# A change to a kernel

A Trainium2 kernel in raw Bass. Each change is traced through the code before it is run; then its result is given, and at the end why.

## The inputs

From the reference program:

~~~python
kernel_name = 'mk_seq_postln_d2_jaxref_r8_c25c16'
~~~

The reference program's inputs, by name, type and shape:

~~~text
L0_attn_x: float32 [8, 256, 128]
L0_attn_Wqkv: float32 [128, 384]
L0_attn_bqkv: float32 [384]
L0_attn_Wproj: float32 [128, 128]
L0_attn_bproj: float32 [128]
L0_ffn_W_exp: float32 [128, 512]
L0_ffn_b_exp: float32 [512]
L0_ffn_up_weights: float32 [9, 256, 2, 2]
L0_ffn_up_bias: float32 [512]
L0_ffn_down_weights: float32 [9, 256, 2, 2]
L0_ffn_W_con: float32 [512, 128]
L0_ffn_b_con: float32 [128]
L0_ffn_down_bias: float32 [128]
L1_attn_Wqa: float32 [128, 64]
L1_attn_Wqb: float32 [64, 128]
L1_attn_Wkva: float32 [128, 32]
L1_attn_Wkvb: float32 [32, 64]
L1_attn_Wout: float32 [128, 128]
L1_attn_bout: float32 [128]
L1_ffn_w_gate: int32 [384, 128]
L1_ffn_w_up: int32 [384, 128]
L1_ffn_w_down: int32 [128, 384]
~~~

## The kernel

This version passes the check below. Parts that the changes do not touch are left out, as marked.

~~~python
import numpy as np
import concourse.bass as bass
from concourse import mybir
from contextlib import ExitStack
NB = 8
T = 256
W = 128
P = 128
H = 16
D = W // H
TOK = NB * T
NT = TOK // P
QT = T // P
HU = 512
HC = HU // P
LOW = 7
HS = 384
SC = HS // P
DEQUANT = float(np.float32(1.0 / 127.0))
QLORA, KVLORA, KVH = 64, 32, 4
FT = 512
NF = TOK // FT
FS = FT // P
EPS = 1e-5
SCALE = float(D) ** -0.5
MASKED = -1e30
BATCHES = 2 * NB
HEADS = BATCHES * H
QUADS = HEADS // 4
STRIPS, GROUPS, STRIP = 4, 4, 32
PARTS, SPREADS = 2, 6
QK_RING, V_RING, E_RING, LN_RING, BANKS = 2, 3, 4, 3, 8
VCOL, VPAD, BLOCK = 32, 264, 32
FAC = 2 ** (LOW + 1) - 2
QUAD, LEAD = 4, 12
AT_MT, HURRY = (-4, 4), BATCHES - 2
AT_QK, AT_QK1, AT_ROPE, AT_HIGH, AT_LOW, AT_SPREAD, AT_CAST = (-44, -36), -48, -36, -32, -28, -24, (-16, -12)
AT_UP0, AT_GELU, AT_DN0, AT_LN0, AT_XT0 = (52, 52, 56, 56), 60, (64, 68), 72, 76
FFN1 = {b: ((40, 40, 48), 64, 68) for b in range(NB, BATCHES)}
FFN1.update({BATCHES - 4: ((40, 40, 52), 60, 68), BATCHES - 3: ((40, 44, 52), 60, 64),
             BATCHES - 2: ((36, 40, 40), 52, 56), BATCHES - 1: ((32, 32, 32), 40, 44)})
SHARED = range(NB, BATCHES - 4)
LATE_GATES = {(BATCHES - 3, 2): HEADS + 4, (BATCHES - 2, 0): HEADS + 8, (BATCHES - 2, 1): HEADS + 12, (BATCHES - 2, 2): HEADS + 12}
BXU, BXD, TURN, JOIN, BV, XB_AT, WF_AT, LATE = (4, 8), 16, 36, 36, 4, 16, 40, 0
AT_XB, AT_XB0 = 36, 88
FINAL = HEADS + 36
STEPS = range(0, FINAL, QUAD)
def batch_at(g, offset, layers=(0, 1)):
    b, rest = divmod(g - offset, H)
    return b if rest == 0 and 0 <= b < BATCHES and b // NB in layers else None
def attention_at(g, offset):
    for b in range(BATCHES):
        if g == H * b + offset + (QUAD if NB <= b < HURRY else 0):
            return b
    return None
def turned_at(g):
    for b in range(BATCHES):
        late = b % 2 == 0 if b < NB else b < BATCHES - 1
        if g == H * b + (AT_LN if b == BATCHES - 1 else AT_XT + QUAD if late else AT_XT):
            return b
    return None
def products_at(g):
    for b in range(BATCHES):
        first = 8 if b < NB and b % 2 == 0 else 12
        if g == H * b + first:
            return 2 * b
    b = attention_at(g, 16)
    return None if b is None else 2 * b + 1
AT_NORM, AT_PROJ, AT_LN, AT_XT = 20, 24, 28, 32
def projected_at(g):
    if g == 0:
        return 2
    for b in range(3, BATCHES):
        if g == H * b + (AT_QK[b % 2] if b < NB else AT_QK1):
            return b
    return None
def values_at(g):
    for b in range(1, BATCHES):
        if g == H * b - (4 if b <= NB else 8):
            return b
    return None
def ups_at(g):
    return [(b, c) for b in FFN1 for c in range(SC) if g == H * b + FFN1[b][0][c]]
def ffn1_at(g, i):
    for b in FFN1:
        if g == H * b + FFN1[b][i]:
            return b
    return None
def shared(i):
    return i // SC + NB in SHARED
def half_at(g, offsets):
    for t in range(2):
        if (b := batch_at(g, offsets[t])) is not None:
            return 2 * b + t
    return None
def order_of(m):
    return QUAD * (m // QUAD) + (m + 2) % QUAD + 1
def tile_at(g, offset):
    n, rest = divmod(g - offset, 2 * H)
    return n if rest == 0 and 0 <= n < NF else None
def block_kernel(nc, x_nat, x_t, wfirst, bfirst, wqk0, wv0, bqk0, bv0, wproj, bproj, u0, d0, fac_u, fac_d, bfw, bup, bcon, bdown,
                 wqa_t, wqb, wkva_t, wkvb, wout, bout, rope_c, rope_s, wi_all, const, causal, out):
    F32, F32R, I32 = mybir.dt.float32, mybir.dt.float32r, mybir.dt.int32
    ALU = mybir.AluOpType
    ACT = mybir.ActivationFunctionType
    AX = mybir.AxisListType
    ctx = ExitStack()
    with ctx:
        def sb(name, shape, dt=F32):
            return ctx.enter_context(nc.sbuf_tensor(name, shape, dt))
        def sem(name):
            return ctx.enter_context(nc.semaphore(name))
        wfirst_sb = sb("wfirst_sb", [P, GROUPS, 2, W])
        bfirst_sb = sb("bfirst_sb", [P, GROUPS, 2])
        wqk_sb = sb("wqk_sb", [P, 2, W])
        bqk_sb = sb("bqk_sb", [P, 2])
        wv_sb = sb("wv_sb", [P, W])
        bv_sb = sb("bv_sb", [P, 1])
        bv_all = sb("bv_all", [P, W])
        wproj_sb = sb("wproj_sb", [P, W])
        bproj_sb = sb("bproj_sb", [P, W])
        u_sb = sb("u_sb", [P, HC, W + 1])
        d_sb = sb("d_sb", [P, HC, W])
        up = [sb(f"up{i}", [P, HC, W + 1]) for i in range(2)]
        down = sb("down", [P, HC, W])
        own = sb("own", [P, HC, W + 1])
        other = sb("other", [P, HC, W + 1])
        room_a, room_c = sb("room_a", [P, 2 * GROUPS * T]), sb("room_c", [P, 4 * HC * FAC])
        def part(room, first, shape):
            size = int(np.prod(shape))
            names = "abcd"[:len(shape)]
            return room[:, first:first + size].rearrange(f"p ({' '.join(names)}) -> p {' '.join(names)}", **dict(zip(names, shape)))
        facs = [part(room_c, i * HC * FAC, [HC, FAC]) for i in range(2)]
        path = [part(room_c, (2 + i) * HC * FAC, [HC, FAC]) for i in range(2)]
        bfw_sb = sb("bfw_sb", [P, 2, 2, 2, HC])
        bup_sb = sb("bup_sb", [P, HC])
        bhid = sb("bhid", [P, HC])
        bcon_sb = sb("bcon_sb", [P, W])
        bdown_sb = sb("bdown_sb", [P, W])
        wup = sb("wup", [P, HU])
        wqa_sb = sb("wqa_sb", [QLORA, W])
        wqb_sb = sb("wqb_sb", [QLORA, W])
        wkva_sb = sb("wkva_sb", [KVLORA, W])
        wkvb_sb = sb("wkvb_sb", [KVLORA, 2 * W])
        wl1 = sb("wl1", [P, 3, W])
        wout_sb = sb("wout_sb", [P, W])
        bout_sb = sb("bout_sb", [P, W])
# ... lines 148 to 164 left out
        QK = sb("QK", [P, QK_RING, GROUPS, 2, T], F32R)
        V = sb("V", [P, V_RING, 4, VPAD])
# ... lines 167 to 171 left out
        E = sb("E", [P, E_RING, 4, 2 * T])
# ... lines 173 to 185 left out
        banks = [ctx.enter_context(nc.psum_tensor(f"bank{i}", [P, 512], F32)) for i in range(BANKS)]
# ... lines 187 to 191 left out
        idle_ready, first_ps, first_out, first_keys = sem("idle_ready"), sem("first_ps"), sem("first_out"), sem("first_keys")
        path_ready = [sem(f"path_ready{i}") for i in range(2)]
        mid_ready = sem("mid_ready")
        bx_ps, bx_out, bd_ps, bd_out = sem("bx_ps"), sem("bx_out"), sem("bd_ps"), sem("bd_out")
        up_ready, wup_ps, wup_ready, bhid_ready = sem("up_ready"), sem("wup_ps"), sem("wup_ready"), sem("bhid_ready")
        wl1_ps, wl1_ready, wf_ready = sem("wl1_ps"), sem("wl1_ready"), sem("wf_ready")
        pool_chain, dve_chain, act_chain = sem("pool_chain"), sem("dve_chain"), sem("act_chain")
        A = {n: sem(f"a_{n}") for n in (
            "qk_ps", "qk_out", "y_out", "rotated", "high_ready", "low_ready", "qk_ready", "v_ps", "v_ready", "sm_ps", "max_done", "mx_ready", "mt_ps", "mt_ready",
            "st_ps", "exp_done", "masked", "pv_ps", "turned", "rec_ready", "at_ready", "att_ready", "proj_ps",
            "res_done", "var_ready", "ln_ready", "xt_ps", "xt_ready", "xb_ready")}
        F0 = {n: sem(f"f0_{n}") for n in (
            "up_ps", "pre_ready", "hid_ready", "down_ps", "res_done", "var_ready", "ln_ready", "xt_ps", "xt_ready", "xb_ready")}
        F1 = {n: sem(f"f1_{n}") for n in (
            "up_ps", "th_ready", "gated", "product", "hid_ready", "down_ps", "res_done", "var_ready", "ln_ready")}
        spread_in = sem("spread_in")
        const_ready, mxp_clean = sem("const_ready"), sem("mxp_clean")
        swapped = [sem(f"swapped{i}") for i in range(2)]
        stored = [sem(f"stored{i}") for i in range(2)]
        def hidden_done(i):
            return (F1["product"], i + 1) if shared(i) else (F1["hid_ready"], i + 1 - SC * len(SHARED))
        def gate_done(i):
            return (F1["gated"], i + 1) if shared(i) else hidden_done(i)
        g_bank = {}
        block = ctx.enter_context(nc.Block())
        def over_partitions(vec):
            return vec.rearrange("(a n) -> a n", a=1).broadcast_to([P, W])
        def layer(b):
            return b // NB
        def place(m):
            b, h = divmod(m, H)
            return b, h // STRIPS, h % STRIPS
        @block.sync
        def _(sp):
            sp.dma_start(xt[:, 0:T], x_t[:, 0:T]).then_inc(ld["x0"], 16)
            sp.dma_start(wqk_sb[:, :, :], wqk0).then_inc(ld["qk"], 16)
            sp.dma_start(bqk_sb[:, :], bqk0).then_inc(ld["qk"], 16)
            sp.dma_start(xt[:, T:2 * T], x_t[:, T:2 * T]).then_inc(ld["x1"], 16)
            sp.dma_start(const_sb[:, :, :], const).then_inc(ld["id"], 16)
            sp.dma_start(xt[:, 2 * T:TOK], x_t[:, 2 * T:TOK]).then_inc(ld["x"], 16)
            sp.dma_start(wv_sb[:, :], wv0).then_inc(ld["v"], 16)
            loads = [(ld["up"], facs[0][:, :, :], fac_u), (ld["up"], u_sb[:, :, :], u0),
                     (ld["bv"], wproj_sb[:, :], wproj), (ld["bv"], bproj_sb[:, :], over_partitions(bproj)), (ld["bvc"], bv_sb[:, :], bv0)]
            for loaded, dst, src in loads:
                sp.dma_start(dst, src).then_inc(loaded, 16)
            late = [(ld["xb"], xb[:, :, :], x_nat)]
            late += [(ld["next"], dst[:, :], over_partitions(src))
                     for dst, src in ((bcon_sb, bcon), (bdown_sb, bdown), (bout_sb, bout))]
            late += [(ld["next"], wout_sb[:, :], wout)]
            late += [(ld["l1"], dst[:, :], src)
                     for dst, src in ((wqa_sb, wqa_t), (wqb_sb, wqb), (wkva_sb, wkva_t), (wkvb_sb, wkvb))]
            late += [(ld["rope"], ropec_sb[:, :, :], rope_c), (ld["rope"], ropes_sb[:, :, :], rope_s),
                     (ld["rope"], mask_sb[:, :], causal), (ld["gate"], wi[:, :, :], wi_all)]
            def spread(b):
                sp.wait_ge(A["low_ready"], b)
                if b > 1:
                    sp.wait_ge(A["qk_ready"], 2 * (b - 1))
                for t in range(PARTS):
                    sp.dma_start(spread_qk[3 * t:P:4, :, :, :], parts[:, b % 2, t, :, :]).then_inc(spread_in, 16)
                for t in range(PARTS):
                    for s in range(2):
                        sp.dma_start(spread_qk[1 + t:P:4, :, s, :], parts[:, b % 2, (s + t) % 2, s, :]).then_inc(spread_in, 16)
            spread(1)
            for loaded, dst, src in ((ld["bf"], bfw_sb[:, :, :, :, :], bfw), (ld["bf"], d_sb[:, :, :], d0),
                                     (ld["bf"], facs[1][:, :, :], fac_d), (ld["bf"], bup_sb[:, :], bup)):
                sp.dma_start(dst, src).then_inc(loaded, 16)
            for g in STEPS:
                if (b := batch_at(g, AT_SPREAD)) is not None and b >= 2:
                    spread(b)
                if (b := projected_at(g - QUAD)) is not None and layer(b) == 1:
                    sp.wait_ge(A["y_out"], b - NB + 1)
                    if b > NB:
                        sp.wait_ge(A["rotated"], b - NB)
                    for lo in range(0, P, STRIP // 2):
                        hi = lo ^ STRIP // 2
                        sp.dma_start(rs[lo:lo + STRIP // 2, :, :], ry[hi:hi + STRIP // 2, :, :]).then_inc(swapped[b % 2], 16)
                i = (g - LATE) // 2
                for loaded, dst, src in late[i:i + 2]:
                    sp.dma_start(dst, src).then_inc(loaded, 16)
                if (b := ffn1_at(g - QUAD, 2)) is not None:
                    i = b - NB
                    sp.wait_ge(F1["ln_ready"], i + 1)
                    done = N1["ln"][:, i % 2, :, :] if b < BATCHES - 1 else NL["ln"][:, 0, :, :]
                    sp.dma_start(out[:, i * QT:(i + 1) * QT, :], done).then_inc(stored[i % 2], 16)
            for i in range(2):
                sp.wait_ge(stored[i], 16 * NB // 2)
        @block.tensor
        def _(pe):
            last_reader = {}
            claimed = [0]
            def take(i, task, semaphore, value):
                if i in last_reader:
                    pe.wait_ge(*last_reader[i])
                last_reader[i] = (semaphore, value)
                g_bank[task] = banks[i]
                return banks[i]
            def claim(task, semaphore, value, g=0):
                i = claimed[0]
                claimed[0] += 1
                if g >= HEADS:
                    return take(i % BANKS, task, semaphore, value)
                assert i < QUAD
                if g + LEAD >= HEADS:
                    return take(QUAD + i, task, semaphore, value)
                if tile_at(g - QUAD, AT_GELU) is None:
                    i = ((0, 2, 3, 1) if g < NB * H else (2, 3, 0, 1))[i]
                return take(QUAD * (g // QUAD % 2) + i, task, semaphore, value)
            def max_scores(m, c):
                b, r, j = place(m)
                rows = slice(STRIP * j, STRIP * (j + 1))
                both = whole[rows, r, :, :] if b == 0 else QK[rows, b % QK_RING, r, :, :]
                if layer(b) == 0:
                    cols, keys = slice(c * T, (c + 1) * T), slice(0, T)
                else:
                    cols, keys = (slice(T, T + P), slice(0, P)) if c == 0 else (slice(0, T), slice(0, T))
                ins = nc.tensor.matmul(g_bank["max", m][:, cols], both[:, 0, c * P:(c + 1) * P], both[:, 1, keys], start=True, stop=True)
                if c == 0:
                    ins.then_inc(A["sm_ps"], 1)
            def exp_scores(m, c):
                b, r, j = place(m)
                rows = slice(STRIP * j, STRIP * (j + 1))
                both = whole[rows, r, :, :] if b == 0 else QK[rows, b % QK_RING, r, :, :]
                q0 = c * P if layer(b) == 1 else 0
                nc.tensor.matmul(g_bank["exp", m][:, c * T:(c + 1) * T - q0], both[:, 1, c * P:(c + 1) * P], both[:, 0, q0:T],
                                 start=(c == 0), stop=False)
            def less_maximum(m):
                b, r, j = place(m)
                rows = slice(STRIP * j, STRIP * (j + 1))
                ones, most = const_r[rows, 1 + r % 2, :], mt[rows, m // 8 % 2, :]
                if layer(b) == 0:
                    ins = nc.tensor.matmul(g_bank["exp", m][:, :].rearrange("p (c t) -> p c t", c=2), ones,
                                           most.unsqueeze(1).broadcast_to([STRIP, 2, T]), start=False, stop=True)
                else:
                    for c in range(2):
                        ins = nc.tensor.matmul(g_bank["exp", m][:, c * T:(c + 1) * T - c * P], ones, most[:, c * P:T],
                                               start=False, stop=(c == 1))
                ins.then_inc(A["st_ps"], 1)
            def banks_for_maxima(maxima, i):
                for m in maxima:
                    take(i % BANKS, ("max", m), A["max_done"], order_of(m))
                    i += 1
                for m in maxima:
                    b, r, j = place(m)
                    if b == 0 and m % QUAD == 2:
                        pe.wait_ge(first_out, 2 * r + 1)
                        if r == 0:
                            pe.wait_ge(first_keys, 1)
                    elif b and m % 8 == 2:
                        pe.wait_ge(A["qk_ready"], 2 * (b - 1) + m % H // 8 + 1)
            def banks_for_exps(exps, i):
                for m in exps:
                    take(i % BANKS, ("exp", m), A["exp_done"], m + 1)
                    i += 1
            def maxima_at_first(maxima, at):
                banks_for_maxima(maxima, at)
                for c in (1, 0):
                    for m in maxima:
                        max_scores(m, c)
            def first_exp_scores():
                banks_for_exps((0, 1), 2)
                for c in range(2):
                    for m in (0, 1):
                        exp_scores(m, c)
            def step_scores(g, at):
                ahead = range(g + LEAD, g + LEAD + QUAD)
                def come_off():
                    if g % 8 == 0:
                        pe.wait_ge(A["mt_ready"], g // 8 + 1)
                    for m in (g, g + 1):
                        less_maximum(m)
                if g == 0:
                    come_off()
                    banks_for_maxima(ahead[2:], at)
                    for c in (1, 0):
                        for m in ahead[2:]:
                            max_scores(m, c)
                else:
                    banks_for_maxima(ahead[2:], at)
                    banks_for_exps((g, g + 1), at + 2)
                    for long in range(2):
                        for m in ahead[2:]:
                            max_scores(m, 1 - long)
                        for m in (g, g + 1):
                            exp_scores(m, long)
                    come_off()
                banks_for_exps((g + 2, g + 3), at + QUAD + 2)
                for c in range(2):
                    for m in (g + 2, g + 3):
                        exp_scores(m, c)
                for m in (g + 2, g + 3):
                    less_maximum(m)
                banks_for_maxima(ahead[:2], at + QUAD)
                for c in (1, 0):
                    for m in ahead[:2]:
                        max_scores(m, c)
            def last_scores(g):
                banks_for_exps(range(g, g + QUAD), 0)
                if g % 8 == 0:
                    pe.wait_ge(A["mt_ready"], g // 8 + 1)
                for long in range(2):
                    for m in range(g, g + QUAD):
                        exp_scores(m, long)
                for m in range(g, g + QUAD):
                    less_maximum(m)
            def project_group(r, i):
                bank = take(i, ("first", r), first_out, 2 * r + 1)
                if r == 0:
                    keys = take(i + 1, "keys", first_keys, 1)
                    pe.wait_ge(ld["x0"], 16)
                    pe.wait_ge(ld["first"], 32)
                elif r == 1:
                    pe.wait_ge(ld["groups"], 16)
                for s in range(2):
                    to = keys if r == 0 and s == 1 else bank
                    ins = nc.tensor.matmul(to[:, s * T:(s + 1) * T], wfirst_sb[:, r, s, :], xt[:, 0:T], start=True, stop=True)
                ins.then_inc(first_ps, 1)
            def turn_maxima(n, bank):
                pe.wait_ge(A["mx_ready"], n + 1)
                if n == 0:
                    pe.wait_ge(const_ready, 1)
                for q in range(QT):
                    ins = nc.tensor.matmul(bank[:, q * P:(q + 1) * P], mxp[:, n % 2, q, :], const_r[:, 0, :], start=True, stop=True)
                ins.then_inc(A["mt_ps"], 1)
            def project(b, bank):
                if layer(b) == 0:
                    if b == 1:
                        pe.wait_ge(ld["x1"], 16)
# ... lines 419 to 421 left out
                elif b % 2 == 0:
                    pe.wait_ge(F0["xt_ready"], (b - NB) // 2 + 1)
                    if b == NB:
                        pe.wait_ge(wl1_ready, 1)
                w = wqk_sb if layer(b) == 0 else wl1
                for s in range(2):
                    ins = nc.tensor.matmul(bank[:, s * T:(s + 1) * T], w[:, s, :], xt[:, (b % NB) * T:(b % NB + 1) * T], start=True, stop=True)
                ins.then_inc(A["qk_ps"], 1)
            def project_values(b, bank):
                if b == 0:
                    pe.wait_ge(ld["v"], 16)
                x0 = (b % NB) * T
                for k in range(QT):
                    ins = nc.tensor.matmul(bank[:, k * P:(k + 1) * P], xt[:, x0 + k * P:x0 + (k + 1) * P],
                                           wv_sb[:, :] if layer(b) == 0 else wl1[:, 2, :], start=True, stop=True)
                ins.then_inc(A["v_ps"], 1)
            def turn_tokens(b, g):
                bank = claim(("xt", b), A["xt_ready"], b + 1, g)
                pe.wait_ge(A["ln_ready"], b + 1)
                for q in range(QT):
                    ins = nc.tensor.transpose(bank[:, q * P:(q + 1) * P], NA["ln"][:, b % LN_RING, q, :], id32[:, :])
                ins.then_inc(A["xt_ps"], 1)
            def project_out(b, g):
                bank = claim(("proj", b), A["res_done"], b + 1, g)
                pe.wait_ge(A["att_ready"], b + 1)
                if b == 0:
                    pe.wait_ge(ld["bv"], 32)
                elif b == NB:
                    pe.wait_ge(ld["next"], 64)
                for q in range(QT):
                    ins = nc.tensor.matmul(bank[:, q * P:(q + 1) * P], att[:, q * P:(q + 1) * P],
                                           (wproj_sb if layer(b) == 0 else wout_sb)[:, :], start=True, stop=True)
                ins.then_inc(A["proj_ps"], 1)
            pe.wait_ge(idle_ready, 1)
# ... lines 456 to 471 left out
            for g in STEPS:
# ... lines 473 to 478 left out
                if (b := projected_at(g)) is not None:
                    semaphore, value = (A["qk_out"], 2 * b) if layer(b) == 0 else (A["y_out"], b - NB + 1)
                    project(b, claim(("qk", b), semaphore, value, g))
                if (b := turned_at(g)) is not None and b < BATCHES - 1:
                    turn_tokens(b, g)
                if attention_at(g, AT_PROJ) == BATCHES - 1:
# ... lines 485 to 511 left out
                if (b := ffn1_at(g, 1)) is not None:
# ... lines 513 to 515 left out
                    for q in range(QT):
                        for c in range(SC):
                            if q == 0 and c == SC - 1 and b == BATCHES - 1:
                                pe.wait_ge(*hidden_done(SC * i + SC - 1))
                            ins = nc.tensor.matmul(bank[:, q * W:(q + 1) * W], hid1[:, i % 2, c, q * P:(q + 1) * P],
                                                   wf[:, 2, c * W:(c + 1) * W], start=(c == 0), stop=(c == SC - 1))
                    ins.then_inc(F1["down_ps"], 1)
                if turned_at(g) == BATCHES - 1:
                    turn_tokens(BATCHES - 1, g)
                if (b := attention_at(g, AT_PROJ)) is not None and b < BATCHES - 1:
                    project_out(b, g)
                if (b := values_at(g)) is not None:
                    project_values(b, claim(("v", b), A["v_ready"], b + 1, g))
                if (n := half_at(g, AT_MT)):
                    turn_maxima(n, claim(("mt", n), A["mt_ready"], n + 1, g))
                if (n := products_at(g)) is not None:
                    b, t = divmod(n, 2)
                    bank = claim(("pv", n), A["turned"], n + 1, g)
                    if layer(b) == 0:
                        pe.wait_ge(A["exp_done"], 8 * (n + 1))
                    else:
# ... lines 537 to 539 left out
                    for e in range(2):
                        if e == 1 and n == 2 * BATCHES - 1:
                            pe.wait_ge(A["masked"], 4 * (n - 2 * NB + 1))
                        for k in range(QT):
                            q0 = k * P if layer(b) == 1 else 0
                            for j in range(STRIPS):
                                col = VPAD * 2 * k + 256 * e + VCOL * (STRIPS * t + j)
                                values = V[:, b % V_RING, :, :].rearrange("p x c -> p (x c)")[:, col:col + VCOL]
                                ins = nc.tensor.matmul(bank[VCOL * j:VCOL * (j + 1), q0:T], values,
                                                       E[:, (2 * n + e) % E_RING, j, k * T:(k + 1) * T - q0],
                                                       start=(e == 0 and k == 0), stop=(e == 1 and k == QT - 1))
                    ins.then_inc(A["pv_ps"], 1)
                for half_tile in range(2):
# ... lines 553 to 561 left out
                                ins = nc.tensor.matmul(bank[:, i * W:(i + 1) * W], hid0[:, c, s * P:(s + 1) * P], down[:, c, :],
                                                       start=(c == 0), stop=(c == HC - 1))
                        ins.then_inc(F0["down_ps"], 1)
                if g == BV:
                    bank = claim("bv", bproj_ready, 1, g)
                    pe.wait_ge(bv_ready, 1)
                    pe.wait_ge(ld["bv"], 32)
                    nc.tensor.matmul(bank[:, 0:W], bv_all[:, :], wproj_sb[:, :], start=True, stop=True).then_inc(bv_ps, 1)
                if g == JOIN:
                    bank = claim("join", wl1_ready, 1, g)
                    pe.wait_ge(ld["l1"], 64)
                    nc.tensor.matmul(bank[:, 0:W], wqa_sb[:, :], wqb_sb[:, :], start=True, stop=True)
                    nc.tensor.matmul(bank[:, W:3 * W], wkva_sb[:, :], wkvb_sb[:, :], start=True, stop=True).then_inc(wl1_ps, 1)
                for i in range(2):
                    if g == BXU[i]:
                        bank = claim(("bxu", i), bx_out, i + 1, g)
                        pe.wait_ge(path_ready[0], 1)
                        for c in range(2):
                            ins = nc.tensor.matmul(bank[:, c * (W + 1):(c + 1) * (W + 1)], path[0][:, 2 * i + c, FAC - P:FAC],
                                                   u_sb[:, 2 * i + c, :], start=True, stop=True)
                        ins.then_inc(bx_ps, 1)
                if g == BXD:
                    bank = claim("bxd", bd_out, 1, g)
                    pe.wait_ge(path_ready[1], 1)
                    pe.wait_ge(mid_ready, 2)
                    for c in range(HC):
                        ins = nc.tensor.matmul(bank[:, c * W:(c + 1) * W], path[1][:, c, FAC - P:FAC], d_sb[:, c, :],
                                               start=True, stop=True)
                    ins.then_inc(bd_ps, 1)
                if g == TURN:
                    bank = claim("turn", wup_ready, 1, g)
                    pe.wait_ge(up_ready, 2)
                    for c in range(HC):
                        ins = nc.tensor.transpose(bank[:, c * P:(c + 1) * P], up[0][:, c, 0:W], id32[:, :])
                    ins.then_inc(wup_ps, 1)
        @block.scalar
        def _(act):
            act.dma_start(wfirst_sb[:, 0, :, :], wfirst[:, 0, :, :]).then_inc(ld["first"], 16)
            act.dma_start(bfirst_sb[:, :, :], bfirst).then_inc(ld["first"], 16)
            act.dma_start(wfirst_sb[:, 1:GROUPS, :, :], wfirst[:, 1:GROUPS, :, :]).then_inc(ld["groups"], 16)
            act.wait_ge(half_ready, 1)
            act.activation(warm[:, :], half[:, 0:1], ACT.Exp).then_inc(act_chain, 1)
            def copy_group(r):
                act.wait_ge(first_ps, r + 1)
                if r == 0:
                    act.wait_ge(ld["first"], 32)
                for s in range(1 if r == 0 else 2):
                    act.activation(whole[:, r, s, :], g_bank["first", r][:, s * T:(s + 1) * T], ACT.Identity,
                                   bias=bfirst_sb[:, r, s:s + 1]).then_inc(first_out, 1)
            def copy_maxima(n):
                act.wait_ge(A["mt_ps"], n + 1)
                if n >= 2:
                    act.wait_ge(A["st_ps"], 8 * (n - 1))
                act.activation(mt[:, n % 2, :], g_bank["mt", n][:, 0:T], ACT.Copy).then_inc(A["mt_ready"], 1)
            def copy_projection(b):
                act.wait_ge(A["qk_ps"], b)
                if layer(b) == 0:
                    if b > 1:
                        act.wait_ge(A["low_ready"], b - 1)
                    elif b == 1:
                        act.wait_ge(ld["qk"], 32)
                    for s in range(2):
                        act.activation(qk[:, s, :], g_bank["qk", b][:, s * T:(s + 1) * T], ACT.Identity,
                                       bias=bqk_sb[:, s:s + 1]).then_inc(A["qk_out"], 1)
                else:
                    if b > NB:
                        act.wait_ge(A["rotated"], b - NB)
                    act.activation(ry[:, :, :], g_bank["qk", b][:, :].rearrange("p (s t) -> p s t", s=2), ACT.Copy)\
                        .then_inc(A["y_out"], 1)
            def high_parts(b):
                if layer(b) == 0:
                    act.wait_ge(A["qk_out"], 2 * b)
                else:
                    act.wait_ge(A["rotated"], b - NB + 1)
                if b > 2:
                    act.wait_ge(A["qk_ready"], 2 * (b - 2))
                act.activation(parts[:, b % 2, 0, :, :].bitcast(F32R), qk[:, :, :], ACT.Copy).then_inc(A["high_ready"], 1)
            def copy_values(b):
                act.wait_ge(A["v_ps"], b + 1)
                if b >= V_RING:
                    act.wait_ge(A["pv_ps"], 2 * (b - V_RING + 1))
                elif b == 0:
                    act.wait_ge(v_clean, 3)
                values = V[:, b % V_RING, :, 0:256].rearrange("p x (s c) -> p x s c", c=VCOL)[:, :, :, 0:D]
                act.activation(values, g_bank["v", b][:, 0:T].rearrange("p (x s d) -> p x s d", x=4, d=D), ACT.Copy)\
                    .then_inc(A["v_ready"], 1)
            copy_group(0)
            copy_projection(1)
            high_parts(1)
            copy_group(1)
            copy_group(2)
            act.wait_ge(ld["id"], 16)
            act.activation(const_r[:, :, :], const_sb[:, :, :], ACT.Copy).then_inc(const_ready, 1)
            copy_group(3)
            copy_values(0)
            copy_maxima(0)
            for g in STEPS:
                for m in range(g, min(g + QUAD, HEADS)):
                    a, j = divmod(m, QUAD)
                    act.wait_ge(A["st_ps"], m + 1)
                    if a >= E_RING:
                        act.wait_ge(A["pv_ps"], (a - E_RING) // 2 + 1)
                    n = 2 * T if layer(m // H) == 0 else T + P
                    act.activation(E[:, a % E_RING, j, 0:n], g_bank["exp", m][:, 0:n], ACT.Exp, scale=SCALE)\
                        .then_inc(A["exp_done"], 1)
                if (n := half_at(g, AT_CAST)) is not None and layer(n // 2) == 1:
                    b, t = divmod(n, 2)
                    act.wait_ge(spread_in, 16 * SPREADS * b)
                    act.wait_ge(A["st_ps"], H * (b - QK_RING) + 8 * (t + 1))
                    act.activation(QK[:, b % QK_RING, 2 * t:2 * t + 2, :, :], spread_qk[:, 2 * t:2 * t + 2, :, :], ACT.Copy).then_inc(A["qk_ready"], 1)
                if (b := projected_at(g)) is not None:
                    copy_projection(b)
                if (b := turned_at(g)) is not None:
                    act.wait_ge(A["xt_ps"], b + 1)
                    x0 = (b % NB) * T
                    act.activation(xt[:, x0:x0 + T], g_bank["xt", b][:, 0:T], ACT.Copy).then_inc(A["xt_ready"], 1)
                if (n := tile_at(g, AT_XT0)) is not None:
                    act.wait_ge(F0["xt_ps"], n + 1)
                    act.activation(xt[:, n * FT:(n + 1) * FT], g_bank["xt0", n][:, :], ACT.Copy).then_inc(F0["xt_ready"], 1)
                for c in range(HC):
                    if (n := tile_at(g, AT_UP0[c])) is not None:
                        if n == 0 and c == 0:
                            act.wait_ge(bhid_ready, 1)
                        if n and c == 0:
                            act.wait_ge(F0["down_ps"], 2 * n)
                        act.wait_ge(F0["up_ps"], HC * n + c + 1)
                        act.activation(hid0[:, c, :], g_bank["up0", n, c][:, :], ACT.Identity, bias=bhid[:, c:c + 1]).then_inc(F0["pre_ready"], 1)
                for b, c in ups_at(g):
                    i = SC * (b - NB) + c
                    act.wait_ge(F1["up_ps"], i + 1)
                    if shared(i):
                        if c == 0 and b >= NB + 2:
                            act.wait_ge(F1["down_ps"], b - NB - 1)
                        act.activation(hid1[:, b % 2, c, :], g_bank["up1", b - NB, c][:, T:2 * T], ACT.Copy)
                    if i >= 2:
                        act.wait_ge(*gate_done(i - 2))
                    act.activation(th[:, i % 2, :], g_bank["up1", b - NB, c][:, 0:T], ACT.Tanh, scale=0.5)\
                        .then_inc(F1["th_ready"], 1)
                if (b := values_at(g)) is not None:
                    copy_values(b)
                if (n := half_at(g, AT_MT)):
                    copy_maxima(n)
                if (b := projected_at(g)) is not None and layer(b) == 0:
                    high_parts(b)
                if (b := batch_at(g, AT_HIGH, (1,))) is not None:
                    high_parts(b)
                if (n := tile_at(g, AT_GELU)) is not None:
                    act.wait_ge(F0["pre_ready"], HC * (n + 1))
                    act.activation(hid0[:, :, :], hid0[:, :, :], ACT.Gelu).then_inc(F0["hid_ready"], 1)
                if g == JOIN:
                    act.wait_ge(wl1_ps, 1)
                    act.activation(wl1[:, :, :], g_bank["join"][:, 0:3 * W].rearrange("p (s w) -> p s w", s=3), ACT.Copy)\
                        .then_inc(wl1_ready, 1)
                for i in range(2):
                    if g == BXU[i]:
                        act.wait_ge(bx_ps, i + 1)
                        act.activation(up[0][:, 2 * i:2 * i + 2, :],
                                       g_bank["bxu", i][:, 0:2 * (W + 1)].rearrange("p (c w) -> p c w", c=2), ACT.Copy).then_inc(bx_out, 1)
                if g == BXD:
                    act.wait_ge(bd_ps, 1)
                    act.activation(down[:, :, :], g_bank["bxd"][:, :].rearrange("p (c w) -> p c w", c=HC), ACT.Copy).then_inc(bd_out, 1)
                if g == TURN:
                    act.wait_ge(wup_ps, 1)
                    act.activation(wup[:, :], g_bank["turn"][:, :], ACT.Copy).then_inc(wup_ready, 1)
        @block.vector
        def _(dve):
            links = [0]
            def link(ins):
                links[0] += 1
                ins.then_inc(dve_chain, 1)
                dve.wait_ge(dve_chain, links[0])
            def statistics(N, first, n, var_ready):
                for s in range(first, first + n):
                    ins = nc.vector.bn_stats(N["stats"][:, s, :], N["r"][:, s, :])
                link(ins)
                for s in range(first, first + n):
                    ins = nc.vector.bn_aggr(N["mv"][:, s, :], N["stats"][:, s, :])
                ins.then_inc(var_ready, 1)
            nc.vector.memset(idle[:, :], 0.0).then_inc(idle_ready, 1)
            def normalise_last(N, parity, ln_ready):
                for s in range(QT):
                    ins = nc.vector.tensor_scalar(N["ln"][:, parity, s, :], N["r"][:, s, :], N["mv"][:, s, 0:1],
                                                  N["rstd"][:, s:s + 1], ALU.subtract, ALU.mult)
                ins.then_inc(ln_ready, 1)
            nc.vector.memset(V[:, :, :, :], 0.0).then_inc(v_clean, 1)
            dve.wait_ge(v_clean, 1)
            for e in range(2):
                for x in range(2):
                    ones = V[:, :, 2 * x + e, :][:, :, 16 - 7 * e:16 - 7 * e + 8 * VCOL - 15]
                    ins = nc.vector.memset(ones[:, :, 0:8 * VCOL - 15:VCOL], 1.0)
                ins.then_inc(v_clean, 1)
            def maximum(m):
                b, r, j = place(m)
                n = m // 8
                i = 2 * j + r % 2
                at = order_of(m)
                dve.wait_ge(A["sm_ps"], at)
                bank = g_bank["max", m]
                if layer(b) == 0:
                    ins = nc.vector.tensor_reduce(mx[:, n % 2, :, i], bank[:, :].rearrange("p (q k) -> p q k", q=QT),
                                                  AX.X, ALU.max, negate=True)
                else:
                    if at == NB * H + 1:
                        dve.wait_ge(ld["rope"], 48)
                    if at >= NB * H + 3:
                        dve.wait_ge(A["max_done"], at - 2)
                    for q, lo, hi in ((1, 0, T), (0, T, T + P)):
                        ins = nc.vector.tensor_tensor_reduce(
                            out=masked_s[:, at % 2, lo:hi], in0=bank[:, lo:hi], in1=mask_sb[:, T + lo - hi:T], scale=-1.0,
                            scalar=3.0e38, op0=ALU.add, op1=ALU.min, accum_out=mx[:, n % 2, q, i:i + 1])
                ins.then_inc(A["max_done"], 1)
            def part_maxima(n):
                dve.wait_ge(A["max_done"], 8 * (n + 1))
                if n >= 2:
                    dve.wait_ge(A["mt_ps"], n - 1)
                elif n == 0:
                    dve.wait_ge(mxp_clean, 1)
                found = mx[:, n % 2, :, :].rearrange("p q (j r) -> p q j r", r=2)
                high, low = [mxp[:, n % 2, :, :].rearrange("p q (j c) -> p q j c", c=STRIP)[:, :, :, i:2 * PARTS:PARTS] for i in range(PARTS)]
                link(nc.vector.tensor_copy(high, found))
                nc.vector.tensor_tensor(low, found, high.bitcast(F32), ALU.subtract).then_inc(A["mx_ready"], 1)
            def gate(b, c):
# ... lines 784 to 793 left out
                link(ins)
                if c == 0 and b >= NB + 2:
                    dve.wait_ge(F1["down_ps"], b - NB - 1)
                nc.vector.tensor_tensor(hid1[:, b % 2, c, :], bank[:, T:2 * T], gated[:, i % 2, :], ALU.mult)\
                    .then_inc(F1["hid_ready"], 1)
            def step_statistics(g):
                if (b := attention_at(g, AT_PROJ)) is not None:
                    dve.wait_ge(A["res_done"], b + 1)
                    statistics(NA, 0, QT, A["var_ready"])
                for half_tile in range(2):
                    if (n := tile_at(g, AT_DN0[half_tile])) is not None:
                        i = 2 * n + half_tile
                        dve.wait_ge(F0["res_done"], i + 1)
                        statistics(N0, 2 * half_tile, 2, F0["var_ready"])
# ... lines 808 to 815 left out
            for g in STEPS:
# ... lines 817 to 821 left out
                for m in (g + LEAD, g + LEAD + 1):
                    if g + LEAD < HEADS:
                        maximum(m)
                if g + LEAD < HEADS and (g + LEAD) % 8 == QUAD:
                    part_maxima((g + LEAD) // 8)
                if g == H * (BATCHES - 1) + AT_LN:
# ... lines 828 to 835 left out
                if (b := ffn1_at(g, 1)) is not None:
                    i = b - NB
                    dve.wait_ge(F1["down_ps"], i + 1)
                    dve.wait_ge(A["ln_ready"], b + 1)
                    if i and b < BATCHES - 1:
                        dve.wait_ge(F1["ln_ready"], i)
                    nc.vector.tensor_tensor((N1 if b < BATCHES - 1 else NL)["r"][:, :, :], g_bank["dn1", i][:, 0:T].rearrange("p (q w) -> p q w", q=QT),
                                            NA["ln"][:, b % LN_RING, :, :], ALU.add).then_inc(F1["res_done"], 1)
                if (b := attention_at(g, AT_PROJ)) is not None:
                    dve.wait_ge(A["proj_ps"], b + 1)
                    if layer(b) == 0 and b % 2 == 0:
                        dve.wait_ge(xb0_ready, b // 2 + 1)
                    if layer(b) == 1 and b % 2 == 0:
                        dve.wait_ge(F0["xb_ready"], (b - NB) // 2 + 1)
                    if b:
# ... lines 851 to 905 left out
        def _(pool):
            links = [0]
            def link(ins):
                links[0] += 1
                ins.then_inc(pool_chain, 1)
                pool.wait_ge(pool_chain, links[0])
            def inverse(N, n):
                link(nc.gpsimd.tensor_scalar(N["ve"][:, :], N["mv"][:, :, 1], 1.0, EPS, ALU.mult, ALU.add))
                return nc.gpsimd.tensor_tensor(N["rstd"][:, :], N["ve"][:, :], half[:, 0:n], ALU.pow)
            def normalise(N, n, parity, ln_ready):
                nc.gpsimd.tensor_scalar(N["nm"][:, :], N["mv"][:, :, 0], -1.0, 0.0, ALU.mult, ALU.add)
                link(inverse(N, n))
                for s in range(n):
                    ins = nc.gpsimd.tensor_scalar(N["ln"][:, parity, s, :], N["r"][:, s, :], N["nm"][:, s:s + 1],
                                                  N["rstd"][:, s:s + 1], ALU.add, ALU.mult)
                ins.then_inc(ln_ready, 1)
# ... lines 922 to 934 left out
            def mix(src, dst, c, stage, n, done):
                def weight(i, chunks=slice(0, HC)):
                    w = bfw_sb[:, c, stage, i, chunks].unsqueeze(2)
                    return w.broadcast_to([P, w.shape[1], n])
                nc.gpsimd.tensor_tensor(own[:, :, 0:n], src, weight(0), ALU.mult)
                pairs = (slice(0, HC, 2), slice(1, HC, 2)) if stage == 0 else (slice(0, 2), slice(2, HC))
                for here, there in (pairs, pairs[::-1]):
                    ins = nc.gpsimd.tensor_tensor(other[:, here, 0:n], src[:, there], weight(1, here), ALU.mult)
                link(ins)
                ins = nc.gpsimd.tensor_tensor(dst, own[:, :, 0:n], other[:, :, 0:n], ALU.add)
                ins.then_inc(done, 1)
            nc.gpsimd.memset(half[:, :], -0.5).then_inc(half_ready, 1)
            nc.gpsimd.memset(mxp[:, :, :, :].bitcast(F32), 0.0).then_inc(mxp_clean, 1)
            def low_parts(b):
                pool.wait_ge(A["high_ready"], b)
                nc.gpsimd.tensor_tensor(parts[:, b % 2, 1, :, :], qk[:, :, :], parts[:, b % 2, 0, :, :], ALU.subtract)\
                    .then_inc(A["low_ready"], 1)
# ... lines 952 to 954 left out
            for g in STEPS:
                if (n := half_at(g, AT_CAST)) is not None and 1 <= n // 2 < NB:
                    b, t = divmod(n, 2)
                    pool.wait_ge(spread_in, 16 * SPREADS * b)
# ... lines 959 to 977 left out
                if g == H * (BATCHES - 1) + AT_LN:
                    pool.wait_ge(A["var_ready"], BATCHES)
                    inverse(NA, QT).then_inc(last_ready, 1)
                if (b := ffn1_at(g, 2)) is not None and b >= HURRY:
                    pool.wait_ge(F1["var_ready"], b - NB + 1)
                    inverse(N1 if b < BATCHES - 1 else NL, QT).then_inc(last_ready, 1)
                for b, c in ups_at(g - QUAD):
                    i = SC * (b - NB) + c
                    if shared(i):
                        pool.wait_ge(F1["gated"], i + 1)
                        nc.gpsimd.tensor_tensor(hid1[:, b % 2, c, :], hid1[:, b % 2, c, :], gated[:, i % 2, :], ALU.mult)\
                            .then_inc(F1["product"], 1)
                if (b := attention_at(g, AT_LN)) is not None and b < BATCHES - 1:
                    if b == 0:
                        pool.wait_ge(half_ready, 1)
# ... lines 993 to 1010 left out
                if (n := tile_at(g, AT_XB0)) is not None:
                    pool.wait_ge(F0["ln_ready"], n + 1)
                    nc.gpsimd.tensor_tensor(xb[:, FS * n:FS * (n + 1), :], N0["ln"][:, n % 2, :, :],
                                            bout_sb[:, :].unsqueeze(1).broadcast_to([P, FS, W]), ALU.add).then_inc(F0["xb_ready"], 1)
                if (b := ffn1_at(g, 2)) is not None and b < HURRY:
                    i = b - NB
                    pool.wait_ge(F1["var_ready"], i + 1)
                    if i >= 2:
                        pool.wait_ge(stored[i % 2], 16 * (i // 2))
                    normalise(N1, QT, i % 2, F1["ln_ready"])
                if (b := batch_at(g, AT_ROPE, (1,))) is not None:
                    if b == NB:
                        pool.wait_ge(ld["rope"], 48)
# ... lines 1024 to 1027 left out
                    nc.gpsimd.tensor_tensor(qk[:, :, :], ry[:, :, :], rs[:, :, :], ALU.add).then_inc(A["rotated"], 1)
                if (b := batch_at(g, AT_LOW)) is not None and b > 1:
                    low_parts(b)
                if (n := tile_at(g, XB_AT)) is not None:
# ... lines 1032 to 1061 left out
def _features():
    j, d, g = np.meshgrid(np.arange(STRIPS), np.concatenate([np.arange(0, D, 2), np.arange(1, D, 2)]), np.arange(GROUPS), indexing="ij")
    return d.ravel(), (STRIPS * g + j).ravel()
def _value_order():
    e, s, j, d = (x.ravel() for x in np.meshgrid(np.arange(2), np.arange(2), np.arange(STRIPS), np.arange(D), indexing="ij"))
    j2, s2, e2, d2 = (x.ravel() for x in np.meshgrid(np.arange(STRIPS), np.arange(2), np.arange(2), np.arange(D), indexing="ij"))
    return (8 * s + 4 * e + j, d), (8 * s2 + 4 * e2 + j2) * D + d2
# ... lines 1069 to 1098 left out
def _pair_layout(up_weights, down_weights):
    f = np.arange(HU)
    out = np.empty((HU, 2, 2, 2), np.float32)
    for i in range(2):
        s = LOW + i
        k, j = (f >> (s + 1) << s) + f % (1 << s), f >> s & 1
        out[:, 0, i, 0], out[:, 0, i, 1] = up_weights[s, k, j, j], up_weights[s, k, j, 1 - j]
        out[:, 1, i, 0], out[:, 1, i, 1] = down_weights[s, k, j, j], down_weights[s, k, 1 - j, j]
    return out.reshape(HC, P, 2, 2, 2).transpose(1, 2, 3, 4, 0)
# ... lines 1108 to 1144 left out
_ORDER = ["x_nat", "x_t", "wfirst", "bfirst", "wqk0", "wv0", "bqk0", "bv0", "wproj", "bproj", "u0", "d0", "fac_u", "fac_d", "bfw", "bup", "bcon",
          "bdown", "wqa_t", "wqb", "wkva_t", "wkvb", "wout", "bout", "rope_c", "rope_s", "wi_all", "const", "causal"]
def kernel(**inputs):
    import concourse.bacc as bacc
    from concourse.bass_utils import run_bass_kernel_spmd
    arrays = _arrays({k: np.asarray(v) for k, v in inputs.items()})
    arrays = {k: np.ascontiguousarray(arrays[k]) for k in _ORDER}
    nc = bacc.Bacc("TRN2", target_bir_lowering=False, num_devices=1)
    args = [nc.dram_tensor(k, v.shape, mybir.dt.from_np(v.dtype), kind="ExternalInput").ap() for k, v in arrays.items()]
    out = nc.dram_tensor("out", (P, NT, W), mybir.dt.float32, kind="ExternalOutput").ap()
    block_kernel(nc, *args, out)
    res = run_bass_kernel_spmd(nc, [arrays], core_ids=[0]).results[0]["out"]
    return res.transpose(1, 0, 2).reshape(NB, T, W)
~~~

## The check

Each version is built for the chip and then run in the instruction-level simulator with its race detector on. The run must end, and the outputs must be finite and agree with the reference within bounds. A version can fail by a data race, a semaphore race, a deadlock, NaN or inf, wrong values, a read of memory that it has not written, or a refusal by the build. The simulator fills memory that was never written with NaN and refuses most reads of bytes that still belong to an earlier tile. The race detector takes semaphore waits and drains, with what follows from them, as order. Queue order serves between TensorE's matmuls and transposes, except in the row-tile case below; on another engine it does not order a compute instruction's write after an earlier compute instruction's read, whatever the distance. It also counts as data races, when nothing orders them, two engines on one PSUM bank and 32-partition quadrant, reads included; two matmuls from different row tiles of one tiling mode into one bank and quadrant; and two Pool instructions in which different Q7 cores both read or both write the same 16 partitions, the cores being counted from each operand's start partition. A wait on an engine's compute instruction covers its earlier compute instructions. Most reads of SBUF or PSUM bytes last written under another tensor's name are refused, padding included.

## Change 1, to the kernel above

~~~diff
--- before.py
+++ after.py
@@ -34,12 +34,12 @@
 FAC = 2 ** (LOW + 1) - 2
 QUAD, LEAD = 4, 12
 AT_MT, HURRY = (-4, 4), BATCHES - 2
-AT_QK, AT_QK1, AT_ROPE, AT_HIGH, AT_LOW, AT_SPREAD, AT_CAST = (-44, -36), -48, -36, -32, -28, -24, (-16, -12)
+AT_QK, AT_QK1, AT_ROPE, AT_HIGH, AT_LOW, AT_SPREAD, AT_CAST, AT_CAST1 = (-44, -36), -48, -36, -32, -28, -24, (-16, -12), (-20, -16)
 AT_UP0, AT_GELU, AT_DN0, AT_LN0, AT_XT0 = (52, 52, 56, 56), 60, (64, 68), 72, 76
 FFN1 = {b: ((40, 40, 48), 64, 68) for b in range(NB, BATCHES)}
 FFN1.update({BATCHES - 4: ((40, 40, 52), 60, 68), BATCHES - 3: ((40, 44, 52), 60, 64),
              BATCHES - 2: ((36, 40, 40), 52, 56), BATCHES - 1: ((32, 32, 32), 40, 44)})
-SHARED = range(NB, BATCHES - 4)
+SHARED = range(NB, BATCHES - 3)
 LATE_GATES = {(BATCHES - 3, 2): HEADS + 4, (BATCHES - 2, 0): HEADS + 8, (BATCHES - 2, 1): HEADS + 12, (BATCHES - 2, 2): HEADS + 12}
 BXU, BXD, TURN, JOIN, BV, XB_AT, WF_AT, LATE = (4, 8), 16, 36, 36, 4, 16, 40, 0
 AT_XB, AT_XB0 = 36, 88
@@ -294,7 +294,7 @@
                 if g + LEAD >= HEADS:
                     return take(QUAD + i, task, semaphore, value)
                 if tile_at(g - QUAD, AT_GELU) is None:
-                    i = ((0, 2, 3, 1) if g < NB * H else (2, 3, 0, 1))[i]
+                    i = (0, 2, 3, 1)[i]
                 return take(QUAD * (g // QUAD % 2) + i, task, semaphore, value)
             def max_scores(m, c):
                 b, r, j = place(m)
@@ -664,7 +664,7 @@
                     n = 2 * T if layer(m // H) == 0 else T + P
                     act.activation(E[:, a % E_RING, j, 0:n], g_bank["exp", m][:, 0:n], ACT.Exp, scale=SCALE)\
                         .then_inc(A["exp_done"], 1)
-                if (n := half_at(g, AT_CAST)) is not None and layer(n // 2) == 1:
+                if (n := half_at(g, AT_CAST1)) is not None and layer(n // 2) == 1:
                     b, t = divmod(n, 2)
                     act.wait_ge(spread_in, 16 * SPREADS * b)
                     act.wait_ge(A["st_ps"], H * (b - QK_RING) + 8 * (t + 1))
~~~

### Trace

1. The hunks.
 - Constants: `AT_CAST1 = (-20, -16)` is added. `SHARED` grows from batches 8..11 to 8..12, which touches `hid1`, `gated`, `th`, the `up1` banks and F1's `gated`, `product` and `hid_ready`.
 - `claim`: from g = 128 on, the claim order over a half of PSUM becomes (0, 2, 3, 1) instead of (2, 3, 0, 1).
 - ScalarE: layer 1's casts into `QK` run one step earlier, on `spread_in`, `st_ps` and `qk_ready`.

2. Does the early cast overwrite `QK` rows still in use? For batch b the cast of t=0 is at g = 16b-20 and waits `A["st_ps"]` >= 16(b-2)+8 = 16b-24. It writes groups 0 and 1, last read for batch b-2 by heads 16b-32..16b-25. `less_maximum` of head 16b-25 gives exactly count 16b-24, and both score products of those heads come earlier on TensorE, where matmuls complete in program order. t=1 waits 16b-16, and its last reader is head 16b-17. For b=8 the values are 104 and 112, for b=15 they are 216 and 224. The waits stayed with the data, so the write is ordered.

3. Can those waits be met where they now stand? At g=108 (b=8, t=0) ScalarE has passed the exp of head 111, so `st_ps` >= 112 already. At g=112 t=1 needs 112, already passed. `spread_in` must reach 768, which needs `spread(8)`, issued by sync at step 104. That needs `low_ready` 8 (Pool step 100), behind `high_ready` 8 (ScalarE step 96) and `rotated` (Pool step 92). Middle b=11: spread at step 152, cast at 156. Last b=15: spread at 216, casts at 220 and 224. Every printed producer lies in an earlier step than the cast, so no printed cycle appears.

4. Are `qk_ready` increments from two engines mixed? Pool supplies n=2..15, the last at g=100, giving 14. ScalarE's first cast waits 768, and `spread(8)` is issued only after `sp.wait_ge(A["qk_ready"], 2 * (b - 1))` = 14. ScalarE's 15th increment is therefore after all of Pool's. The same wait protects `spread_qk`: `spread(9)` waits 16, i.e. both casts of batch 8. `high_parts(b)` waits 2(b-2) before it reuses `parts`, unchanged.

5. TensorE's first use of batch b is m = 16b+2 at step 16b-12, with `qk_ready` >= 2b-1. The value still names the same cast, now done earlier.

6. Batch 12 becomes shared, i = 12, 13, 14. ScalarE copies the bank's second half into `hid1[:, 0, c, :]`, after `F1["down_ps"]` >= 3 at c=0. That third increment is batch 10's down product, the slot's previous reader. The tanh follows on ScalarE, and its `th_ready` increment covers the copy for a waiter. Pool multiplies after `gated` >= 13, 14, 15, at steps 236, 236 and 248, all before FINAL = 292. The loop over `ups_at(g - QUAD)` reaches them.

7. Counts at the boundary: `hidden_done(14)` is (`product`, 15); `hidden_done(15)` is (`hid_ready`, 1), since `SC * len(SHARED)` = 15. The non-shared branch starts at i=15, so `hid_ready` starts at 1 there. `gate_done(13)` is (`gated`, 14), used by tanh 15 before it overwrites `th[:, 1, :]`. These agree.

8. Is `hid1` slot 0 safe when VectorE writes batch 14? It waits `down_ps` >= 5, the product of batch 12, which itself needs the Pool products. For slot 1, batch 13 waits 4, batch 11's. What protects `gated[:, 1, :]` between Pool's product 13 and VectorE's gate 15 is in `gate`, left out; so are the `up1` claims' release and the gates' steps. Both would have met the same hand-over at i=12 before, with formulas that follow `SHARED`.

9. Could VectorE and Pool lock at the hand-over? Product 13 is at Pool step 236 and product 14 at 248, while batch 13's ups are at 248, 252 and 260. Batch 12's down product is at g=252, after product 14 at 248. Pool's step 244 waits `var_ready` 4, coming from batch 11's down at 240, whose hidden chunks are older. No loop is seen.

10. The new bank order: does any claim escape a reader? Every route goes through `take`, which waits `last_reader[i]` before handing the bank over, whatever the permutation. (0, 2, 3, 1) is still a permutation, so four claims get four banks.

11. A cycle would need the third claim, now on bank 3 rather than 0, to be released only after work behind the next use of bank 3. The printed readers of `qk`, `xt`, `v`, `mt` and `dn1` banks run in the claim's own step, ahead of the next step's exps. The readers of `up1` and `pv` are partly left out; printed tanh and copies are in the same step. Every bank of the half is taken by the next step's scores either way, so only the moment moves.

12. Weighing: the riskiest access is the early ScalarE write of `QK`, closed by `act.wait_ge(A["st_ps"], H * (b - QK_RING) + 8 * (t + 1))`. The remaining doubt is a deadlock through unseen gate placement, then a `gated` race. The forecast is that the version passes.

Verdict before the run: it passes the check (chance of passing: 87 in 100).

### Result

The version passed the check.

## Why change 1 passed

A near version read memory that it had not written, or went out of bounds:

~~~text
RuntimeError: Attempt to read data for sbuf tensor QK (id: 50) accessed memory that's uninitialized
~~~

From that version to this one:

~~~diff
--- before.py
+++ after.py
@@ -35,5 +35,5 @@
 QUAD, LEAD = 4, 12
 AT_MT, HURRY = (-4, 4), BATCHES - 2
-AT_QK, AT_QK1, AT_ROPE, AT_HIGH, AT_LOW, AT_SPREAD, AT_CAST = (-44, -36), -48, -36, -32, -28, -24, (-20, -16)
+AT_QK, AT_QK1, AT_ROPE, AT_HIGH, AT_LOW, AT_SPREAD, AT_CAST, AT_CAST1 = (-44, -36), -48, -36, -32, -28, -24, (-16, -12), (-20, -16)
 AT_UP0, AT_GELU, AT_DN0, AT_LN0, AT_XT0 = (52, 52, 56, 56), 60, (64, 68), 72, 76
 FFN1 = {b: ((40, 40, 48), 64, 68) for b in range(NB, BATCHES)}
@@ -665,5 +665,5 @@
                     act.activation(E[:, a % E_RING, j, 0:n], g_bank["exp", m][:, 0:n], ACT.Exp, scale=SCALE)\
                         .then_inc(A["exp_done"], 1)
-                if (n := half_at(g, AT_CAST)) is not None and layer(n // 2) == 1:
+                if (n := half_at(g, AT_CAST1)) is not None and layer(n // 2) == 1:
                     b, t = divmod(n, 2)
                     act.wait_ge(spread_in, 16 * SPREADS * b)
~~~

The early casts could most easily have broken batch 1. `AT_CAST` also sets the step of Pool's layer 0 casts, through `half_at(g, AT_CAST)` with `1 <= n // 2 < NB`. In the near version it was `(-20, -16)`, so n=2 (batch 1, t=0) would fall at g = 16 - 20 = -4. `STEPS = range(0, FINAL, QUAD)` starts at 0, so that cast is never issued. The n=3 cast, at g = 0, then gives `qk_ready` its first increment. TensorE's wait for head 18 needs only 1, so it can pass while groups 0 and 1 of `QK` slot 1 are unwritten. The message names `QK` as uninitialized. Head 18 at step 4 is the likely reader, since the message names no instruction. Pool's cast body is left out.

This version keeps `AT_CAST` at `(-16, -12)`, which puts batch 1's casts at g = 0 and 4. Only ScalarE's `half_at(g, AT_CAST1)` is earlier, and its first cast is at g = 128 - 20 = 108, inside `STEPS`. `act.wait_ge(A["st_ps"], H * (b - QK_RING) + 8 * (t + 1))` still holds each cast until the slot's last readers are done. The deciding rule comes from the code: an offset that lands outside `STEPS` issues nothing. The refusal of unwritten bytes is the check's.

The trace in hindsight. The forecast was right. Steps 2 to 4 decided it: the slot's readers, the first ScalarE cast at g=108, and Pool's increments n=2..15 reaching 14 at g=100. There is one gap: the trace never asked why a separate `AT_CAST1` was needed, nor placed batch 1's cast against the first step, which is where the near version failed. Step 4 counted n=2 among Pool's casts without giving its step, g=0. Steps 8, 9 and 11 rested partly on left-out lines (`gate`, the `up1` claims, some readers). The pass settles the doubts about deadlock and a `gated` race for the simulator only; chip behaviour is not run.

To carry over. When an offset that schedules work relative to a batch is moved earlier, list every loop that uses it and check that the first batch's step still lies inside the step range; a dropped first trip can also let a counting wait be met by a later piece's increment.
